# A change to a kernel

A Trainium2 kernel in raw Bass. Each change is traced through the code before it is run; then its result is given, and at the end why.

## The inputs

The reference program's inputs, by name, type and shape:

~~~text
x: float32 [4, 1024, 256]
ctx_1024: float32 [4, 77, 256]
L0_xattn_Wq: float32 [256, 1024]
L0_xattn_bq: float32 [1024]
L0_xattn_Wk: float32 [256, 1024]
L0_xattn_bk: float32 [1024]
L0_xattn_Wv: float32 [256, 1024]
L0_xattn_bv: float32 [1024]
L0_xattn_Wo: float32 [1024, 256]
L0_xattn_bo: float32 [256]
L0_xattn_gamma: float32 [256]
L0_xattn_beta: float32 [256]
L0_ffn_Wg: float32 [256, 32]
L0_ffn_W1: float32 [32, 256, 128]
L0_ffn_W2: float32 [32, 128, 256]
L0_ffn_W3: float32 [32, 256, 128]
L0_ffn_Ws1: float32 [256, 256]
L0_ffn_Ws2: float32 [256, 256]
L0_ffn_Ws3: float32 [256, 256]
~~~

## The kernel

This version passes the check below. Parts that the changes do not touch are left out, as marked.

~~~python
import itertools
from contextlib import ExitStack
import concourse.bass as bass
from concourse import mybir
F32 = mybir.dt.float32
BF16 = mybir.dt.bfloat16
U8 = mybir.dt.uint8
I32 = mybir.dt.int32
U32 = mybir.dt.uint32
ALU = mybir.AluOpType
ACT = mybir.ActivationFunctionType
AX = mybir.AxisListType.X
P = 128
BANK = 512
# ... lines 15 to 17 left out
def attention_moe_kernel(nc, x, ctx, Wq, bq, Wk, bk, Wv, bv, Wo, bo, gamma, beta,
                         Wg, W1, W2, W3, Ws1, Ws2, Ws3, out):
    B, S, D = x.shape
    SK = ctx.shape[1]
# ... lines 22 to 24 left out
    E, _, H = W1.shape
    HS = Ws1.shape[1]
    TOPK = 4
    EPS_LN, EPS_ATT = 1e-5, 1e-3
    T = B * S
# ... lines 30 to 35 left out
    HB = BANK // SK
    SB = -(-NH // HB)
    TG = 4
    GT = TG * P
    NT = T // P
    NG = NT // TG
    CAP = 4 * T * TOPK // E
    REG = CAP + P
    DUMMY = E * REG
    FILLER = DUMMY + P
    TRASH = FILLER + P
    ROW = D + 2 * E
    Y_AT, W_AT = D, D + E
    NX = 8
    BLOCKS = -(-((T * TOPK + E * (P - 1)) // P) // NX) * NX
# ... lines 51 to 55 left out
    YPAIRS = TOPK * T
# ... lines 57 to 62 left out
    assert YPAIRS == NT * GT and NG == 2 * B and KC == 2 and HS == 2 * P and H == P and SB == 3 and BLOCKS <= 2 * P and TG * D == E * E and P % E == 0 and E & (E - 1) == 0
    xt = x.rearrange("b s d -> (b s) d")
    ot = out.rearrange("b s d -> (b s) d")
    lists = nc.dram_tensor("expert_lists", [TRASH + P, ROW], F32, kind="Internal").ap()
    xn2T_d = nc.dram_tensor("xn2T_d", [NG, P, KC * GT], F32, kind="Internal").ap()
    x2_d = nc.dram_tensor("x2_d", [T, D], F32, kind="Internal").ap()
    y_d = nc.dram_tensor("y_d", [YROWS, D], F32, kind="Internal").ap()
    with ExitStack() as stack:
        def sb(name, shape, dt=F32, scope=stack):
            return scope.enter_context(nc.sbuf_tensor(name, shape, dt))
# ... lines 73 to 79 left out
        A = avo[:, :, 0:KC * HK].rearrange("p b (k n) -> p k b n", k=KC)
        VO = avo[:, :, KC * HK:AVO].rearrange("p b (c n) -> p b c n", c=CK)
        MIDDLE = (a_at + (B - 1) * AVO) // EW
        wq_sb = big[:, 0:KC * HD].rearrange("p (k n) -> p k n", k=KC)
        xs = [big[:, KC * HD:KC * HD + TG * D].rearrange("p (t d) -> p t d", t=TG)]
        assert KC * HD + TG * D <= a_at and a_at + B * AVO <= E * EW
# ... lines 86 to 92 stand in the diff
        block_i = sb("block_i", [P, 2])
        block_m = sb("block_m", [P, 2], I32)
        block_e = sb("block_e", [P, 2], I32)
        ln1 = sb("ln1", [P, NT, 2])
        ln1g = sb("ln1g", [P, 2, TG, 2])
        wg = sb("wg", [P, KC, E])
# ... lines 99 to 103 left out
        filler = sb("filler", [P, ROW])
        dummy_rows = sb("dummy_rows", [P, ROW])
        pair = sb("pair", [P, TG, TOPK])
        before_sum = sb("before_sum", [P, 2, E], BF16)
# ... lines 108 to 139 left out
        sg = sm[:, 0, 0:KC * GT].rearrange("p (k n) -> p k n", k=KC)
        sh = sm[:, 1, 0:KC * GT].rearrange("p (k n) -> p k n", k=KC)
# ... lines 142 to 153 left out
        p1 = ExitStack()
        xnT = sb("xnT", [P, 2, KC, P], scope=p1)
        nmax = sb("nmax", [P, 2, NH], scope=p1)
        ssum = sb("ssum", [P, 2, NH], scope=p1)
        sinv = sb("sinv", [P, 2, NH], scope=p1)
        res = sb("res", [P, TG, D], scope=p1)
        scaled = sb("scaled", [P, TG, D], scope=p1)
        xres = sb("xres", [P, 2, TG, D], scope=p1)
        x2 = sb("x2", [P, 2, TG, D], scope=p1)
        rows = sb("rows", [P, 2, TG, ROW], scope=p1)
        xn2T = sb("xn2T", [P, KC, GT], scope=p1)
        st2 = sb("st2", [P, TG, 6], scope=p1)
        mv2 = sb("mv2", [P, TG, 2], scope=p1)
        nw2 = sb("nw2", [P, 4, TG], scope=p1)
        st3 = sb("st3", [P, TG, 6], scope=p1)
        mv3 = sb("mv3", [P, TG, 2], scope=p1)
        nw3 = sb("nw3", [P, 4, TG], scope=p1)
        nmr3 = sb("nmr3", [P, TG], scope=p1)
        logits = sb("logits", [P, TG, E], scope=p1)
        lmax = sb("lmax", [P, TG], scope=p1)
# ... lines 174 to 191 stand in the diff
        nupto = scaled[:, :, :].rearrange("p t d -> p (t d)").rearrange("p (e f) -> p e f", e=E)
        p1.close()
        xblk = sb("xblk", [P, NX, ROW])
        xbT = sb("xbT", [P, 2, KC, P])
        eg = sb("eg", [P, 2, P])
        eh = sb("eh", [P, NH4, P])
# ... lines 198 to 201 left out
        final_at = RING * TOPK * TG * D
        gate_at = final_at + RING * TG * D
        assert gate_at + 2 * KC * GT <= E * EW
        ysum = big[:, 0:final_at].rearrange("p (i t k d) -> p i t k d", i=RING, k=TOPK, t=TG)
        final = big[:, final_at:gate_at].rearrange("p (i t d) -> p i t d", i=RING, t=TG)
        sg_end = big[:, gate_at:gate_at + KC * GT].rearrange("p (k n) -> p k n", k=KC)
        sh_end = [x.rearrange("p (k n) -> p k n", k=KC)
                  for x in (big[:, gate_at + KC * GT:gate_at + 2 * KC * GT], early[:, 1, :, :].rearrange(as_k))]
# ... lines 210 to 217 left out
        def head_scores(h0, h1):
            at = h0 // HB * BANK + h0 % HB * SK
            return scores_ps[:, at:at + (h1 - h0) * SK]
        s = {n: sem(n) for n in """consts_raw consts upto_raw upto_ready
            ld_ctx ld_bias ld_wq ld_wk ld_wk2 ld_wv ld_wo ld_bc ld_small weights ld_base zeroed filled dummy_filled
            p0_psum p0_act p0_dve bo_h_ready bq_ready voT_padded wq_shift_ready wq_shifted
            ln1_stats ln1_aggr ln1_step ln1_ready ln1g_ready pad_ready
            xn_ready xt_psum xnT_sbuf scores_psum nmax_ready exped inverted probs_ready
# ... lines 226 to 233 stand in the diff
            ysum_step""".split()}
        ld_xs = [sem(f"ld_xs{i}") for i in range(NXS)]
        ld_xin = [sem(f"ld_xin{t}") for t in range(TG)]
        ld_xres = [sem(f"ld_xres{p}") for p in range(2)]
        lists_ready = [sem(f"lists_ready{p}") for p in range(2)]
        x2_stored = [sem(f"x2_stored{p}") for p in range(2)]
# ... lines 240 to 247 left out
        def wait(eng, name, n):
            if not isinstance(n, int) or n > 0:
                eng.wait_ge(s[name] if isinstance(name, str) else name, n)
        def counter(eng, name, first, by):
            due = eng.alloc_register(f"due_{name}")
            eng.reg_mov(due, first)
            def wait_due(n):
                if isinstance(n, int):
                    wait(eng, name, n)
                else:
                    eng.wait_ge(s[name], due)
                    eng.reg_add(due, due, by)
            return wait_due
        def ago(j, p, d):
            return j + (p - d) // 2, (p - d) % 2
        def live(j, p):
            return not isinstance(j, int) or 0 <= 2 * j + p < NG
        def tile_ago(j, p, t, d):
            return (*ago(j, p, -((t - d) // TG)), (t - d) % TG)
        def num(j, p, t=None):
            return j * 2 + p if t is None else j * (2 * TG) + (p * TG + t)
        def wrap(n, size):
            return n % size
        def phase1(eng, step, first=1):
# ... lines 272 to 276 left out
            with eng.Fori(first, NG // 2) as j:
# ... lines 278 to 283 left out
        def turns(eng, stages, order, n, load_turn=None):
# ... lines 285 to 292 left out
            with eng.Fori(1, BLOCKS // n) as i:
                turn(i, range(n), lambda q, lag: False)
            turn(BLOCKS // n, range(LAG), lambda q, lag: q >= lag)
        def packed_table(eng, name, row, n):
            assert n // PACK % 2 == 0
            regs = [eng.alloc_register(f"{name}{k}") for k in range(2)]
            def load_turn(i):
                values = {0: eng.snap(regs[0], min_val=0, max_val=2 ** 31 - 1)} if not isinstance(i, int) or i else {}
                def of_block(q):
                    w, byte = (q + PACK) // PACK, (q + PACK) % PACK
                    if w not in values:
                        eng.reg_load([regs[w % 2]], tabp[row:row + 1, bass.ds(i * (n // PACK) + w, 1)])
                        values[w] = eng.snap(regs[w % 2], min_val=0, max_val=2 ** 31 - 1)
# ... lines 306 to 335 left out
        def p0_moved(eng, *qs):
            for e in ("act", "dve"):
                last = max((moved_by[e].index(q) for q in qs if mover[q] == e), default=None)
                if last is not None:
                    eng.wait_ge(s["p0_" + e], last + 1)
        def p0_bank(q):
            return bank(banks[q])
        def phase0_over(eng):
            eng.wait_ge(s["ln1_ready"], 1)
            eng.wait_ge(s["p0_act"], len(moved_by["act"]))
            eng.wait_ge(s["p0_dve"], len(moved_by["dve"]))
        def phase1_over(eng):
            for p in range(2):
# ... lines 349 to 355 stand in the diff
            regs = [eng.alloc_register(f"fill{parts[0][0]}_{k}") for k in range(max(e1 - e0 for e0, e1 in parts))]
            for e0, e1 in parts:
                eng.reg_load(regs[:e1 - e0], fill_at[0:1, e0:e1])
                for r in regs[:e1 - e0]:
                    at = eng.snap(r, min_val=0, max_val=DUMMY - P)
                    eng.dma_start(lists[bass.ds(at, P), :].rearrange("(a b) n -> a (b n)", a=16),
                                  lists[FILLER:FILLER + P, :].rearrange("(a b) n -> a (b n)", a=16)
                                  ).then_inc(s["filled"], 16)
        sums_upto = list(itertools.accumulate(TOPK if g < MID else TOPK - 1 for g in range(NG)))
        def summed(eng, g):
            if g < MID:
                eng.wait_ge(s["ysum_step"], sums_upto[g])
            else:
                eng.wait_ge(s["z_added"], 2 * (g + 1))
# ... lines 370 to 373 left out
        def _(sp):
            def load_w(w_sb, w, name):
                sp.dma_start(w_sb, w.rearrange("(k p) n -> p k n", p=P)).then_inc(s[name], 16)
            def load_xs(g):
                if g >= NXS:
                    sp.wait_ge(s["ln1_stats"], (g - NXS + 1) * TG)
                sp.dma_start(xs[g % NXS], xt[g * GT:(g + 1) * GT, :].rearrange("(t p) d -> p t d", p=P)
# ... lines 381 to 406 left out
            def load_experts(e0, e1, name):
                for k in range(KC):
                    for i, w in enumerate((W1, W3)):
                        at = (2 * k + i) * H
                        sp.dma_start(ew[:, e0:e1, at:at + H], w[e0:e1, k * P:(k + 1) * P, :].rearrange("e p n -> p e n")
# ... lines 412 to 416 left out
            def step(j, p, t):
# ... lines 418 to 422 left out
                jn, pn = ago(j, p, -1)
# ... lines 424 to 426 left out
                if live(j, p):
                    sp.dma_start(y_d[bass.ds(num(j, p, t) * GT, GT), :].rearrange("(p r) d -> p r d", p=P),
                                 zero[:, :].unsqueeze(1).to_broadcast([P, TG, D])).then_inc(s["zeroed"], 16)
                if t == 2 and live(j, p):
                    wait(sp, "x2_ready", num(*ago(j, p, 1)) * TG)
                    sp.dma_start(xres[:, p, :, :], xt[bass.ds(num(j, p) * GT, GT), :]
                                 .rearrange("(t p) d -> p t d", p=P)).then_inc(ld_xres[p], 16)
                if t == 3 and live(*ago(j, p, 1)):
                    jh, ph = ago(j, p, 1)
                    wait(sp, "x2_ready", (num(jh, ph) + 1) * TG)
                    sp.dma_start(x2_d[bass.ds(num(jh, ph) * GT, GT), :].rearrange("(t p) d -> p t d", p=P),
                                 x2[:, ph, :, :]).then_inc(x2_stored[ph], 16)
                if t == 1 and live(*ago(j, p, 2)):
                    jh, ph = ago(j, p, 2)
# ... lines 441 to 455 left out
            def load_x2g(g):
                sp.dma_start(x2g[g], x2_d[g * GT:(g + 1) * GT, :].rearrange("(p t) d -> p t d", p=P)
# ... lines 458 to 469 left out
            def store_base(g):
                wait(sp, "z_added", (g + 1) * 2)
                sp.dma_start(x2_d[g * GT:(g + 1) * GT, :].rearrange("(p t) d -> p t d", p=P), x2g[g]
# ... lines 473 to 496 left out
            def load_turn(i):
# ... lines 498 to 501 left out
                for q in range(NX):
                    at = sp.snap(first_row[q], min_val=0, max_val=DUMMY)
                    wait(sp, "eo_ready", (i - 1) * NX + (q + 1))
                    sp.dma_start(xblk[:, q, :], lists[bass.ds(at, P), :]).then_inc(ld_x[q], 16)
# ... lines 506 to 512 left out
            with sp.Fori(2, NG + 2) as i:
                load_turn(i)
                sp.dma_start(base[:, bass.ds((i - 2) * TG, TG), :], x2_d[bass.ds((i - 2) * GT, GT), :]
# ... lines 516 to 525 left out
            def load_y(g):
                if g >= RING:
                    summed(sp, g - RING)
                sp.dma_start(ysum[:, g % RING, :, :, :], y_d[g * GT * TOPK:(g + 1) * GT * TOPK, :]
                             .rearrange("(p t k) d -> p t k d", t=TG, k=TOPK)).then_inc(ld_y[g % RING], 16)
            def store_final(g):
                summed(sp, g)
                sp.dma_start(ot[g * GT:(g + 1) * GT, :].rearrange("(p t) d -> p t d", p=P), final[:, g % RING, :, :]
# ... lines 534 to 543 left out
        def _(pool):
            kw = dict(allow_small_or_imprecise_dtypes=True)
            raw = [pool.memset(ident[:, :], 0.0),
# ... lines 547 to 549 left out
                   pool.memset(before_sum[:, :, :], 0.0),
                   pool.iota(iota_e[:, :], [[1, E]], base=0, channel_multiplier=0, **kw),
# ... lines 552 to 556 left out
                   pool.iota(pair[:, :, :], [[P * TOPK, TG], [1, TOPK]], base=0, channel_multiplier=TOPK, **kw),
# ... lines 558 to 561 left out
            for rows_sb, at in ((filler, YPAIRS), (dummy_rows, YPAIRS + E * P)):
                pool.iota(rows_sb[:, Y_AT:W_AT], [[P, E]], base=at, channel_multiplier=1, **kw).then_inc(s["consts_raw"], 1)
# ... lines 564 to 567 left out
            pool.wait_ge(s["consts_raw"], len(raw) + 4)
            pool.memset(zero[:, :], 0.0).then_inc(s["consts"], 1)
            def mark_upto():
                phase0_over(pool)
                pool.memset(upto[:, :, :], 1.0).then_inc(s["upto_raw"], 1)
                pool.wait_ge(s["upto_raw"], 1)
                pool.affine_select(out=upto[:, :, :], in_=upto[:, :, :], compare_op=ALU.is_ge, fill=0.0, base=0,
                                   pattern=[[1, E], [-1, E]], channel_multiplier=0).then_inc(s["upto_ready"], 1)
                pool.wait_ge(s["ld_bc"], 32)
            slots_due = counter(pool, "slot_ready", 2, 1)
            def scatter_rows(jh, ph, first, last):
                for i in range(first, last):
                    tt, k = i // TOPK, i % TOPK
                    pool.indirect_dma_start(
                        out=lists, out_offset=bass.IndirectOffsetOnAxis(ap=slot[:, ph, tt, k:k + 1], axis=0),
                        in_=rows[:, ph, tt, :], in_offset=None).then_inc(lists_ready[ph], 16)
            def step(j, p, t):
                if isinstance(j, int) and num(j, p, t) == TG:
# ... lines 586 to 596 stand in the diff
                    pool.tensor_tensor(e3, e3, sinv[:, t % 2, :].unsqueeze(2).to_broadcast([P, NH, SK]), ALU.mult
                                       ).then_inc(s["probs_ready"], 1)
                if t == 0 and live(*ago(j, p, 1)):
                    jx, px = ago(j, p, 1)
                    wait(pool, ld_xres[px], (jx + 1) * 16)
                    pool.tensor_tensor(xres[:, px, :, :], xres[:, px, :, :],
# ... lines 603 to 609 stand in the diff
            outputs_due = counter(pool, "eo_ready", NX + 1, 1)
            def scatter_block(i, q):
                wait(pool, "yrow_ready", i * NX + (q + 1))
                outputs_due(i * NX + (q + 1))
                pool.indirect_dma_start(
                    out=y_d, out_offset=bass.IndirectOffsetOnAxis(ap=yrow[:, q:q + 1], axis=0),
# ... lines 616 to 621 left out
        def p0_copy(eng, dst, src, bias=None):
            if eng == "act":
# ... lines 624 to 628 left out
            return nc.vector.tensor_scalar(dst, src, bias, None, ALU.add)
# ... lines 630 to 655 left out
        def _(act):
# ... lines 657 to 677 left out
            def take_pos(jr, pr):
                g = num(jr, pr)
                wait(act, "slot_e_ready", g)
                wait(act, "prefix_psum", g + 1)
                nc.scalar.activation(pos[:, :, :].rearrange("p t e -> p (t e)"), m_ps[:, 0:TG * E], ACT.Copy
                                     ).then_inc(s["pos_sbuf"], 1)
# ... lines 684 to 689 left out
            def exp_logits(jr, pr):
                wait(act, "lshifted", num(jr, pr) + 1)
                nc.scalar.activation(lexp[:, :, :], lexp[:, :, :], ACT.Exp).then_inc(s["lexped"], 1)
            def make_rows(jr, pr, tiles):
                for tt in tiles:
                    wait(act, lists_ready[pr], jr * (16 * TG * TOPK))
                    wait(act, "nmr3_ready", num(jr, pr) + 1)
                    nc.scalar.activation(rows[:, pr, tt, 0:D], x2[:, pr, tt, :], ACT.Identity,
                                         scale=nw3[:, 2, tt:tt + 1], bias=nmr3[:, tt:tt + 1]
                                         ).then_inc(s["rows_ready"], 1)
# ... lines 700 to 722 left out
            for q in moved_by["act"]:
# ... lines 724 to 734 left out
                for t, at in enumerate(exps_at):
                    if q in at:
                        c = at.index(q)
# ... lines 738 to 745 left out
            def step(j, p, t):
                if isinstance(j, int) and 0 <= num(j, p, t) < 2:
                    return
                g1, g2 = ago(j, p, 1), ago(j, p, 2)
# ... lines 750 to 752 left out
                if t == 3 and live(*g2):
                    take_pos(*g2)
                if t == 0 and live(*g2):
                    move_xn2T(*g2, 0)
                if live(j, p):
                    move_xnT(jn, pn, tn)
                if t == 1 and live(*g2):
                    exp_logits(*g2)
                if live(j, p):
                    exp_scores(j, p, t)
                if t == 3 and live(*g1):
                    make_rows(*g1, (0, 1))
# ... lines 765 to 768 left out
                if t == 0 and live(*g2):
                    take_logits(*g2)
                if t == 3 and live(*g1):
                    make_rows(*g1, (2, 3))
# ... lines 773 to 783 left out
            last_group = NG // 2 - 1, 1
            shared_silu(1, 1)
            make_rows(*last_group, range(TG))
            move_xn2T(*last_group, 0)
            move_xn2T(*last_group, 1, o_ps)
            wait(act, "inverted", NT)
            nc.scalar.activation(ssum[:, 0, 0:1], zero[:, 0:1], ACT.Exp)
            take_logits(*last_group)
            exp_logits(*last_group)
            take_pos(*last_group)
# ... lines 794 to 811 left out
            def move_eo(b, q, e):
# ... lines 813 to 815 left out
                nc.scalar.activation(eo[:, x, :], bank(6 + q % 2)[:, 0:D], ACT.Copy,
                                     scale=xblk[:, x, bass.ds(e + W_AT, 1)]).then_inc(s["eo_ready"], 1)
# ... lines 818 to 822 left out
        def rsqrt(dve, name, base, var, eps, w):
            def after(i):
                dve.wait_ge(s[name], base + i)
            nc.vector.tensor_scalar(w[:, 0, :], var, eps, None, ALU.add).then_inc(s[name], 1)
# ... lines 827 to 830 left out
            nc.vector.tensor_scalar(w[:, 2, :].bitcast(I32), w[:, 1, :].bitcast(I32), -1.0, float(RSQRT_SEED),
                                    ALU.mult, ALU.add).then_inc(s[name], 1)
            for k in range(NEWTON):
                after(3 + 3 * k)
                nc.vector.tensor_tensor(w[:, 3, :], w[:, 2, :], w[:, 2, :], ALU.mult).then_inc(s[name], 1)
                after(4 + 3 * k)
                nc.vector.scalar_tensor_tensor(w[:, 1, :], w[:, 3, :], -0.5, w[:, 0, :], ALU.mult, ALU.mult
                                               ).then_inc(s[name], 1)
                after(5 + 3 * k)
                nc.vector.scalar_tensor_tensor(w[:, 2, :], w[:, 1, :], 1.5, w[:, 2, :], ALU.add, ALU.mult
                                               ).then_inc(s[name], 1)
        @block.vector
        def _(dve):
# ... lines 844 to 850 left out
            def shift_wq():
                dve.wait_ge(s["p0_act"], moved_by["act"].index(("wq", HP - 1)) + 1)
                dve.wait_ge(s["bq_ready"], 1)
                nc.vector.scalar_tensor_tensor(wq_shift[:, :], wq_sum[:, :], -1.0 / D, bq_d[:, :], ALU.mult, ALU.add
                                               ).then_inc(s["wq_shift_ready"], 1)
                dve.wait_ge(s["wq_shift_ready"], 1)
                for j in range(HP):
                    nc.vector.tensor_scalar(wqT[:, j, :], wqT[:, j, :], wq_shift[:, j:j + 1], None, ALU.add
                                            ).then_inc(s["wq_shifted"], 1)
            nc.vector.memset(voT[:, :, HK:HKP], 0.0).then_inc(s["voT_padded"], 1)
            def norm1(half):
# ... lines 862 to 870 left out
                nc.vector.scalar_tensor_tensor(w[:, 3, :], mean, -1.0, w[:, 2, :], ALU.mult, ALU.mult
                                               ).then_inc(s["ln1_step"], 1)
                dve.wait_ge(s["ln1_step"], done + RSQRT_OPS + 2)
                nc.vector.tensor_scalar(of_half[:, :, 1], w[:, 3, :], 1.0, None, ALU.add).then_inc(s["ln1_ready"], 1)
            def group_ln1(j, p):
# ... lines 876 to 878 left out
                nc.vector.tensor_scalar(ln1g[:, p, :, :], ln1[:, bass.ds(wrap(num(j, p), NG) * TG, TG), :], 1.0, None, ALU.mult
                                        ).then_inc(s["ln1g_ready"], 1)
            def maxima(j, p, t):
                n = num(j, p, t)
                wait(dve, "exped", (n - 1) * SB)
                for i, (h0, h1) in enumerate(((0, 2 * HB), (2 * HB, NH))):
# ... lines 885 to 889 left out
                    nc.vector.tensor_reduce(mx.rearrange("p (b h) -> p b h", b=2) if i == 0 else mx, sc, AX, ALU.max,
# ... lines 891 to 898 left out
            for q in products:
                if q == ("k", 1):
                    p0_moved(dve, ("bias",))
                    nc.vector.tensor_scalar(bq_d[:, :], biasT[:, 0:HP], 1.0 / D, None, ALU.mult
                                            ).then_inc(s["bq_ready"], 1)
                    nc.vector.tensor_scalar(bo_h[:, :], biasT[:, 3 * HP:NB], 1.0 / NH, None, ALU.mult
# ... lines 905 to 931 left out
            res_stats_due = counter(dve, "res_stats", 4 * TG, TG)
            x2_stats_due = counter(dve, "x2_stats", 4 * TG, TG)
            probs_due = counter(dve, "prob_ready", 3, 1)
            tops_due = counter(dve, "top_ready", 3 * TG, TG)
# ... lines 936 to 940 left out
            def second_center(jh, ph):
                g = num(jh, ph)
                for t in range(TG):
                    wait(dve, "mv2_ready", g * TG + (t + 1))
                    wait(dve, "x2_ready", (g - 1) * TG + (t + 1))
                    nc.vector.scalar_tensor_tensor(scaled[:, t, :], res[:, t, :], mv2[:, t, 0:1], gamma_b[:, :],
                                                   ALU.subtract, ALU.mult).then_inc(s["scaled_ready"], 1)
            def second_scale(jh, ph):
                g = num(jh, ph)
                wait(dve, "mv2_ready", (g + 1) * TG)
                rsqrt(dve, "ln2_step", g * RSQRT_OPS, mv2[:, :, 1], EPS_ATT, nw2)
            def residual(jh, ph):
# ... lines 953 to 955 left out
                for t in range(TG):
                    wait(dve, "scaled_ready", g * TG + (t + 1))
                    wait(dve, x2_stored[ph], jh * 16)
                    wait(dve, "rows_ready", (g - 1) * TG)
                    nc.vector.scalar_tensor_tensor(x2[:, ph, t, :], scaled[:, t, :], nw2[:, 2, t:t + 1],
                                                   xres[:, ph, t, :], ALU.mult, ALU.add).then_inc(s["x2_ready"], 1)
# ... lines 962 to 969 left out
            def third_scale(jh, ph):
                g = num(jh, ph)
                wait(dve, "rows_ready", g * TG)
# ... lines 973 to 975 left out
                nc.vector.scalar_tensor_tensor(nmr3[:, :], mv3[:, :, 0], -1.0, nw3[:, 2, :], ALU.mult, ALU.mult
                                               ).then_inc(s["nmr3_ready"], 1)
            def over_e(a):
                return a.unsqueeze(2).to_broadcast([P, TG, E])
            def shift_logits(jh, ph):
                g = num(jh, ph)
                wait(dve, "logits_sbuf", g + 1)
                nc.vector.tensor_reduce(lmax[:, :], logits[:, :, :], AX, ALU.max).then_inc(s["lmax_ready"], 1)
                wait(dve, "lmax_ready", g + 1)
                nc.vector.tensor_tensor(lexp[:, :, :], logits[:, :, :], over_e(lmax[:, :]), ALU.subtract
                                        ).then_inc(s["lshifted"], 1)
            def choose(jh, ph):
                g = num(jh, ph)
                wait(dve, "lexped", g + 1)
                nc.vector.tensor_reduce(lsum[:, :], lexp[:, :, :], AX, ALU.add).then_inc(s["lsum_ready"], 1)
# ... lines 991 to 998 stand in the diff
                tops_due((g + 1) * TG)
                for t in range(TG):
                    nc.vector.max_index(topi[:, t, :], top[:, t, :], prob[:, t, :]).then_inc(s["topi_ready"], 1)
            def mark(jh, ph):
                g = num(jh, ph)
# ... lines 1004 to 1054 stand in the diff
                                        ).then_inc(s["picked_ready"], 1)
                wait(dve, "picked_ready", g + 1)
                nc.vector.tensor_reduce(slotf[:, :, :], picked[:, :, :, :], AX, ALU.add).then_inc(s["slotf_ready"], 1)
                wait(dve, "slotf_ready", g + 1)
                nc.vector.tensor_scalar(slot[:, ph, :, :], slotf[:, :, :], trash_p[:, 0:1], None, ALU.add
# ... lines 1060 to 1066 stand in the diff
                    shift_logits(*g2)
                if live(j, p):
                    maxima(j, p, t)
                if isinstance(j, int) and num(j, p) == 0:
                    stats1(NXS + 2 * (t - 2))
# ... lines 1072 to 1080 stand in the diff
                    choose(*g2)
                    mark(*g2)
                if t == 2 and live(*g1):
                    second_center(*g1)
                    second_scale(*g1)
# ... lines 1086 to 1093 stand in the diff
                    wait(dve, "scaled_ready", m + 1 - TG)
                    wait(dve, "out_psum", m + 1)
                    nc.vector.tensor_tensor(res[:, tm, :], o_ps[:, 0:D], xn[:, tm, :], ALU.add
                                            ).then_inc(s["res_ready"], 1)
                    wait(dve, "res_ready", m + 1)
                    nc.vector.bn_stats(st2[:, tm, :], res[:, tm, :]).then_inc(s["res_stats"], 1)
                if t == 0 and live(*g2):
                    g = num(*g2)
                    wait(dve, "xn2T_stored", g * 16)
                    wait(dve, "xn2T_psum", g * 2 + 2)
                    nc.vector.tensor_copy(xn2T[:, :, 2 * P:4 * P], m_ps.rearrange("p (k n) -> p k n", k=KC)
# ... lines 1105 to 1110 stand in the diff
                    third_norm(*g1)
            phase1(dve, step, 2)
            drain(step, 0, 1)
            def shared_gate(g, c):
                wait(dve, "z_psum", (g if g <= MID else g - 1) * 2)
                wait(dve, "s_silu", g * 2 + (c + 1))
                sg_in, sh_out = (sg, sh) if g < MID else (sg_end, sh_end[g % 2])
                nc.vector.tensor_tensor(sh_out[:, c, :], sg_in[:, c, :], bank(2 + c), ALU.mult).then_inc(s["s_gated"], 1)
            def add_shared(g):
                wait(dve, ld_x2g[g % 2], 32 if g != 1 else 16)
                for half in range(2):
                    wait(dve, "z_psum", g * 2 + (half + 1))
# ... lines 1123 to 1136 stand in the diff
            shared_gate(1, 0)
            add_shared(0)
            shared_gate(1, 1)
# ... lines 1140 to 1146 stand in the diff
                tab_ops[0] += 1
                dve.wait_ge(s["tab_step"], tab_ops[0])
# ... lines 1149 to 1156 stand in the diff
            tab_op(nc.vector.memset(tabp[:, :], 0))
            tab_op(nc.vector.tensor_scalar(nblk_i[:, 0, :], count[:, :], float(P - 1), None, ALU.add))
            tab_op(nc.vector.tensor_scalar(nblk_i[:, 1, :], nblk_i[:, 0, :], P.bit_length() - 1, None,
                                           ALU.logical_shift_right))
            tab_op(nc.vector.tensor_copy(nblk[:, :], nblk_i[:, 1, :]))
            dve.wait_ge(s["upto_ready"], 1)
            tab_op(nc.vector.tensor_tensor(nupto[:, :, :], upto[:, :, :],
                                           nblk[:, :].unsqueeze(1).to_broadcast([P, E, E]), ALU.mult))
            tab_op(nc.vector.tensor_reduce(blocks_upto[:, :], nupto[:, :, :], AX, ALU.add))
            shared_gate(3, 0)
            tab_op(nc.vector.tensor_tensor(past[:, :, :], blocks_upto[:, :].unsqueeze(1).to_broadcast([P, 2, E]),
                                           block_i[:, :].unsqueeze(2).to_broadcast([P, 2, E]), ALU.is_le))
            tab_op(nc.vector.tensor_tensor(pastn[:, :, :], past[:, :, :],
                                           nblk[:, :].unsqueeze(1).to_broadcast([P, 2, E]), ALU.mult))
            expert, first, at, row, row1, past_end, turn_e, turned = (tabw[:, i, :] for i in range(8))
            tab_op(nc.vector.tensor_reduce(expert, past[:, :, :], AX, ALU.add))
            tab_op(nc.vector.tensor_reduce(first, pastn[:, :, :], AX, ALU.add))
            tab_op(nc.vector.tensor_tensor(at, block_i[:, :], first, ALU.subtract))
            tab_op(nc.vector.tensor_scalar(row, expert, float(REG), None, ALU.mult))
            tab_op(nc.vector.scalar_tensor_tensor(row1, at, float(P), row, ALU.mult, ALU.add))
            tab_op(nc.vector.tensor_scalar(tabf[:, :, 0], row1, float(DUMMY), None, ALU.min))
            tab_op(nc.vector.tensor_scalar(tabf[:, :, 1], expert, float(E - 1), None, ALU.min))
            tab_op(nc.vector.tensor_scalar(past_end, expert, float(E), None, ALU.is_ge))
            tab_op(nc.vector.tensor_scalar(block_e[:, :], block_m[:, :], E - 1, None, ALU.bitwise_and))
            tab_op(nc.vector.tensor_copy(turn_e, block_e[:, :]))
            tab_op(nc.vector.tensor_tensor(turned, past_end, turn_e, ALU.mult))
# ... lines 1183 to 1192 left out
            def move_block(b, q, e):
# ... lines 1194 to 1202 left out
                nc.vector.tensor_copy(yrow[:, x:x + 1], xblk[:, x, bass.ds(e + Y_AT, 1)]).then_inc(s["yrow_ready"], 1)
            def gate(b, q, _):
                wait(dve, "eo_psum", b + (1 - NH4))
                wait(dve, "eg_ready", b + 1)
                nc.vector.tensor_tensor(eh[:, q % NH4, :], eg[:, q % 2, :], bank(2 + q % 2)[:, P:2 * P], ALU.mult
                                        ).then_inc(s["eh_ready"], 1)
            turns(dve, {0: move_block, AT_UP: gate}, (0, AT_UP), NX, packed_table(dve, "of_w3", 2, NX))
            def sum_group(g):
                p = g % RING
                terms = [base[:, g * TG:(g + 1) * TG, :]] if g < MID else []
                terms += [ysum[:, p, :, k, :] for k in range(TOPK)]
                wait(dve, ld_y[p], (g // RING + 1) * 16)
                so_far, done = terms[0], sums_upto[g] - len(terms) + 1
                for n, term in enumerate(terms[1:]):
# ... lines 1217 to 1222 left out
                    nc.vector.tensor_tensor(out_sb, term, so_far, ALU.add).then_inc(s["ysum_step"], 1)
                    so_far = out_sb
                if g >= MID:
                    wait(dve, "ysum_step", sums_upto[g])
                    wait(dve, stored[p], g // RING * 16)
                    for half in range(2):
                        wait(dve, "z_psum", g * 2 + (half + 1))
                        nc.vector.tensor_tensor(final[:, p, 2 * half:2 * half + 2, :],
                                                bank(z_bank(g) + half).rearrange("p (t d) -> p t d", t=2),
                                                so_far[:, 2 * half:2 * half + 2, :], ALU.add).then_inc(s["z_added"], 1)
# ... lines 1233 to 1250 left out
        def _(pe):
# ... lines 1252 to 1345 left out
            def transpose_rows(jr, pr, half, ps=m_ps):
                for tt in range(2):
                    for k in range(KC):
                        last = transpose(ps[:, (k * 2 + tt) * P:(k * 2 + tt + 1) * P],
                                         rows[:, pr, half * 2 + tt, k * P:(k + 1) * P])
# ... lines 1351 to 1356 left out
            def step(j, p, t):
# ... lines 1358 to 1362 left out
                jh, ph = ago(j, p, 1)
                j2, p2 = ago(j, p, 2)
                if t == 2 and live(j2, p2):
                    wait(pe, "earlier_ready", num(j2, p2))
                    wait(pe, "logits_sbuf", num(j2, p2) + 1)
                    wait(pe, "mask_ready", num(j2, p2) + 1)
                    for tt in range(TG):
                        counts = m_ps[:, tt * E:(tt + 1) * E]
                        mm(counts, before[:, :], mask[:, tt, :], start=True, stop=False)
                        for earlier in range(tt):
                            mm(counts, onesb[:, :], mask[:, earlier, :], start=False, stop=False)
                        last = mm(counts, onesb[:, :], before_sum[:, p2, :], start=False, stop=True)
                    last.then_inc(s["prefix_psum"], 1)
                if t == 0 and live(j2, p2):
                    wait(pe, "pos_sbuf", num(j2, p2))
                    wait(pe, "rows_ready", num(j2, p2) * TG + 2)
                    transpose_rows(j2, p2, 0)
# ... lines 1380 to 1394 left out
                if t == 0 and live(j2, p2):
                    wait(pe, "xn2T_sbuf", num(j2, p2) * 2 + 1)
                    wait(pe, "rows_ready", num(j2, p2) * TG + 4)
                    transpose_rows(j2, p2, 1)
                if live(jm, pm):
                    transpose_probs(jm, pm, tm)
                if t == 0 and live(j2, p2):
                    wait(pe, "xn2T_sbuf", num(j2, p2) * 2 + 2)
# ... lines 1403 to 1438 left out
            def last_rows():
                wait(pe, "pos_sbuf", NG - 1)
                wait(pe, "rows_ready", (NG - 1) * TG + 2)
                transpose_rows(NG // 2 - 1, 1, 0)
                wait(pe, "res_ready", NT)
                wait(pe, "rows_ready", NG * TG)
# ... lines 1445 to 1460 left out
            pe.wait_ge(s["earlier_ready"], NG)
            mm(o_ps[:, 0:E], onesb[:, :], before_sum[:, NG % 2, :], start=True, stop=True
# ... lines 1463 to 1532 left out
~~~

## The check

Each version is built for the chip and then run in the instruction-level simulator with its race detector on. The run must end, and the outputs must be finite and agree with the reference within bounds. A version can fail by a data race, a semaphore race, a deadlock, NaN or inf, wrong values, a read of memory that it has not written, or a refusal by the build. The simulator fills memory that was never written with NaN and refuses most reads of bytes that still belong to an earlier tile.

## Change 1, to the kernel above

~~~diff
--- before.py
+++ after.py
@@ -86,7 +86,7 @@
         ident = sb("ident", [P, P])
         before = sb("before", [P, P], BF16)
         onesb = sb("onesb", [P, P], BF16)
-        iota_e = sb("iota_e", [P, E])
+        iota_e = sb("iota_e", [P, E], BF16)
         region = sb("region", [P, E])
         region0 = sb("region0", [P, E])
         trash_p = sb("trash_p", [P, 1])
@@ -174,18 +174,19 @@
         lsum = sb("lsum", [P, TG], scope=p1)
         linv = sb("linv", [P, TG], scope=p1)
         lexp = sb("lexp", [P, TG, E], scope=p1)
-        prob = sb("prob", [P, TG, E], scope=p1)
         top = sb("top", [P, TG, 8], scope=p1)
         topi = sb("topi", [P, TG, 8], U32, scope=p1)
-        topf = sb("topf", [P, TG, TOPK], scope=p1)
-        onehot = sb("onehot", [P, TG, TOPK, E], scope=p1)
+        topf = sb("topf", [P, TG, TOPK], BF16, scope=p1)
+        onehot = sb("onehot", [P, TG, TOPK, E], BF16, scope=p1)
+        mask2 = sb("mask2", [P, TG, 2, E], BF16, scope=p1)
         mask = sb("mask", [P, TG, E], BF16, scope=p1)
-        gsum = sb("gsum", [P, E], scope=p1)
+        gsum2 = sb("gsum2", [P, 2, E], BF16, scope=p1)
+        gsum = sb("gsum", [P, E], BF16, scope=p1)
+        choice2 = sb("choice2", [P, TG, E], BF16, scope=p1)
+        choice = sb("choice", [P, TG, E], BF16, scope=p1)
         pos = sb("pos", [P, TG, E], scope=p1)
-        valid = sb("valid", [P, TG, E], scope=p1)
         base_e = sb("base_e", [P, TG, E], scope=p1)
         slot_e = sb("slot_e", [P, TG, E], scope=p1)
-        pairs_e = sb("pairs_e", [P, TG, TOPK, E], scope=p1)
         picked = sb("picked", [P, TG, TOPK, E], scope=p1)
         slotf = sb("slotf", [P, TG, TOPK], scope=p1)
         slot = sb("slot", [P, 2, TG, TOPK], U32, scope=p1)
@@ -226,8 +227,8 @@
             pt_psum pT_sbuf out_psum res_ready res_stats mv2_ready scaled_ready ln2_step xb_ready x2_ready
             x2_stats mv3_ready ln3_step nmr3_ready rows_ready xn2T_psum xn2T_sbuf xn2T_stored
             logits_psum logits_sbuf lmax_ready lshifted lexped lsum_ready linv_ready prob_ready top_ready topi_ready
-            topf_ready onehot_ready mask_ready gsum_ready earlier_ready prefix_psum pos_sbuf valid_ready base_ready
-            slot_e_ready picked_ready slotf_ready slot_ready pairs_e_ready rows_of_y_ready pair_ready weights_ready
+            topf_ready onehot_ready mask2_ready mask_ready gsum2_ready gsum_ready earlier_ready prefix_psum pos_sbuf base_ready
+            slot_e_ready picked_ready slotf_ready slot_ready choice2_ready choice_ready rows_of_y_ready pair_ready
             count_psum tab_step fill_ready tab_psum tab_ready
             s_psum s_silu s_gated z_psum z_added
             xbT_psum xbT_sbuf eh_psum eg_ready eh_ready w1_ready w3_ready yrow_ready eo_psum eo_ready
@@ -349,7 +350,7 @@
                 eng.wait_ge(lists_ready[p], 16 * TG * TOPK * NG // 2)
                 eng.wait_ge(x2_stored[p], 16 * NG // 2)
             eng.wait_ge(s["xn2T_stored"], 16 * NG)
-            eng.wait_ge(s["weights_ready"], NG)
+            eng.wait_ge(s["prob_ready"], NG)
             eng.wait_ge(s["xnT_sbuf"], NT + 1)
         SP_FILLS, ACT_FILLS = 21, 26
         def fill_lists(eng, parts):
@@ -586,11 +587,7 @@
                     mark_upto()
                 jh, ph = ago(j, p, 3)
                 if t == 0 and live(jh, ph):
-                    wait(pool, "rows_ready", (num(jh, ph) + 1) * TG)
-                    wait(pool, "rows_of_y_ready", num(jh, ph) + 1)
-                    wait(pool, "weights_ready", num(jh, ph) + 1)
-                    slots_due(num(jh, ph) + 1)
-                    scatter_rows(jh, ph, 0, 6 if live(j, p) else 1)
+                    scatter_rows(jh, ph, 4, 7 if live(j, p) else 5)
                 if live(j, p):
                     wait(pool, "inverted", num(j, p, t) + 1)
                     e3 = sm[:, t % 2, 0:HK].rearrange("p (h k) -> p h k", h=NH)
@@ -603,7 +600,14 @@
                                        beta_b[:, :].unsqueeze(1).to_broadcast([P, TG, D]), ALU.add
                                        ).then_inc(s["xb_ready"], 1)
                 if t < 3 and live(jh, ph):
-                    scatter_rows(jh, ph, *((6 if live(j, p) else 1, 9), (9, 13), (13, 16))[t])
+                    scatter_rows(jh, ph, *((7 if live(j, p) else 5, 8), (8, 12), (12, 16))[t])
+                j2, p2 = ago(j, p, 2)
+                if t == 3 and live(j2, p2):
+                    wait(pool, "rows_ready", (num(j2, p2) + 1) * TG)
+                    wait(pool, "rows_of_y_ready", num(j2, p2) + 1)
+                    wait(pool, "prob_ready", num(j2, p2) + 1)
+                    slots_due(num(j2, p2) + 1)
+                    scatter_rows(j2, p2, 0, 4)
             phase1(pool, step, 2)
             drain(step, 0, 2 * TG + 2)
             pool.wait_ge(s["zeroed"], 16 * NT)
@@ -991,8 +995,9 @@
                 wait(dve, "lsum_ready", g + 1)
                 nc.vector.reciprocal(linv[:, :], lsum[:, :]).then_inc(s["linv_ready"], 1)
                 wait(dve, "linv_ready", g + 1)
-                nc.vector.tensor_tensor(prob[:, :, :], lexp[:, :, :], over_e(linv[:, :]), ALU.mult
-                                        ).then_inc(s["prob_ready"], 1)
+                wait(dve, lists_ready[ph], jh * (16 * TG * TOPK))
+                prob = rows[:, ph, :, W_AT:ROW]
+                nc.vector.tensor_tensor(prob, lexp[:, :, :], over_e(linv[:, :]), ALU.mult).then_inc(s["prob_ready"], 1)
                 probs_due(g + 1)
                 for t in range(TG):
                     nc.vector.max(top[:, t, :], prob[:, t, :]).then_inc(s["top_ready"], 1)
@@ -1004,51 +1009,52 @@
                 wait(dve, "topi_ready", (g + 1) * TG)
                 nc.vector.tensor_copy(topf[:, :, :], topi[:, :, 0:TOPK]).then_inc(s["topf_ready"], 1)
                 wait(dve, "topf_ready", g + 1)
-                nc.vector.tensor_tensor(onehot[:, :, :, :].rearrange("p t k e -> p (t k) e"),
-                                        iota_e[:, :].unsqueeze(1).to_broadcast([P, TG * TOPK, E]),
-                                        topf[:, :, :].rearrange("p t k -> p (t k)").unsqueeze(2)
-                                        .to_broadcast([P, TG * TOPK, E]), ALU.is_equal).then_inc(s["onehot_ready"], 1)
-                wait(dve, "onehot_ready", g + 1)
-                with nc.allow_low_precision(reason="sums of at most one 1"):
-                    nc.vector.tensor_reduce(mask[:, :, :], onehot[:, :, :, :].rearrange("p t k e -> p t e k"), AX,
-                                            ALU.add).then_inc(s["mask_ready"], 1)
-                wait(dve, "mask_ready", g + 1)
-                wait(dve, "prefix_psum", g)
-                nc.vector.tensor_reduce(gsum[:, :], mask[:, :, :].rearrange("p t e -> p e t"), AX, ALU.add
-                                        ).then_inc(s["gsum_ready"], 1)
-                wait(dve, "gsum_ready", g + 1)
-                nc.vector.tensor_tensor(before_sum[:, 1 - ph, :], before_sum[:, ph, :], gsum[:, :], ALU.add
-                                        ).then_inc(s["earlier_ready"], 1)
-            def label_pairs(jh, ph):
-                g = num(jh, ph)
-                wait(dve, "pair_ready", g)
-                nc.vector.tensor_tensor(pairs_e[:, :, :, :].rearrange("p t k e -> p (t k) e"),
-                                        onehot[:, :, :, :].rearrange("p t k e -> p (t k) e"),
-                                        pair[:, :, :].rearrange("p t k -> p (t k)").unsqueeze(2)
-                                        .to_broadcast([P, TG * TOPK, E]), ALU.mult).then_inc(s["pairs_e_ready"], 1)
-                wait(dve, "pairs_e_ready", g + 1)
-                nc.vector.tensor_scalar(pair[:, :, :], pair[:, :, :], float(GT * TOPK), None, ALU.add).then_inc(s["pair_ready"], 1)
+                with nc.allow_low_precision(reason="whole numbers below 256"):
+                    nc.vector.tensor_tensor(onehot[:, :, :, :].rearrange("p t k e -> p (t k) e"),
+                                            iota_e[:, :].unsqueeze(1).to_broadcast([P, TG * TOPK, E]),
+                                            topf[:, :, :].rearrange("p t k -> p (t k)").unsqueeze(2)
+                                            .to_broadcast([P, TG * TOPK, E]), ALU.is_equal).then_inc(s["onehot_ready"], 1)
+                    wait(dve, "onehot_ready", g + 1)
+                    nc.vector.tensor_tensor(mask2[:, :, :, :], onehot[:, :, 0:2, :], onehot[:, :, 2:4, :], ALU.add
+                                            ).then_inc(s["mask2_ready"], 1)
+                    wait(dve, "mask2_ready", g + 1)
+                    wait(dve, "prefix_psum", g)
+                    nc.vector.tensor_tensor(mask[:, :, :], mask2[:, :, 0, :], mask2[:, :, 1, :], ALU.add
+                                            ).then_inc(s["mask_ready"], 1)
+                    wait(dve, "mask_ready", g + 1)
+                    nc.vector.tensor_tensor(gsum2[:, :, :], mask[:, 0:2, :], mask[:, 2:4, :], ALU.add
+                                            ).then_inc(s["gsum2_ready"], 1)
+                    wait(dve, "gsum2_ready", g + 1)
+                    nc.vector.tensor_tensor(gsum[:, :], gsum2[:, 0, :], gsum2[:, 1, :], ALU.add
+                                            ).then_inc(s["gsum_ready"], 1)
+                    wait(dve, "gsum_ready", g + 1)
+                    nc.vector.tensor_tensor(before_sum[:, 1 - ph, :], before_sum[:, ph, :], gsum[:, :], ALU.add
+                                            ).then_inc(s["earlier_ready"], 1)
             def label_rows(jh, ph):
                 g = num(jh, ph)
-                wait(dve, "pairs_e_ready", g + 1)
+                with nc.allow_low_precision(reason="whole numbers below 256"):
+                    wait(dve, "onehot_ready", g + 1)
+                    nc.vector.scalar_tensor_tensor(choice2[:, :, :], onehot[:, :, 2, :], 2.0, onehot[:, :, 1, :],
+                                                   ALU.mult, ALU.add).then_inc(s["choice2_ready"], 1)
+                    wait(dve, "choice2_ready", g + 1)
+                    nc.vector.scalar_tensor_tensor(choice[:, :, :], onehot[:, :, 3, :], 3.0, choice2[:, :, :],
+                                                   ALU.mult, ALU.add).then_inc(s["choice_ready"], 1)
+                wait(dve, "choice_ready", g + 1)
+                wait(dve, "pair_ready", g)
                 wait(dve, lists_ready[ph], jh * (16 * TG * TOPK))
-                with nc.allow_low_precision(reason="whole numbers, sums of one of them and zeros"):
-                    nc.vector.tensor_reduce(rows[:, ph, :, Y_AT:W_AT],
-                                            pairs_e[:, :, :, :].rearrange("p t k e -> p t e k"), AX, ALU.add
-                                            ).then_inc(s["rows_of_y_ready"], 1)
-                nc.vector.tensor_tensor(rows[:, ph, :, W_AT:ROW], prob[:, :, :], mask[:, :, :], ALU.mult
-                                        ).then_inc(s["weights_ready"], 1)
+                nc.vector.tensor_tensor(rows[:, ph, :, Y_AT:W_AT], choice[:, :, :], over_e(pair[:, :, 0]), ALU.add
+                                        ).then_inc(s["rows_of_y_ready"], 1)
+                wait(dve, "rows_of_y_ready", g + 1)
+                nc.vector.tensor_scalar(pair[:, :, :], pair[:, :, :], float(GT * TOPK), None, ALU.add).then_inc(s["pair_ready"], 1)
             def place(jh, ph):
                 g = num(jh, ph)
                 wait(dve, "pos_sbuf", g + 1)
-                nc.vector.tensor_scalar(valid[:, :, :], pos[:, :, :], float(CAP), None, ALU.is_lt
-                                        ).then_inc(s["valid_ready"], 1)
                 nc.vector.tensor_tensor(base_e[:, :, :], pos[:, :, :],
                                         region[:, :].unsqueeze(1).to_broadcast([P, TG, E]), ALU.add
                                         ).then_inc(s["base_ready"], 1)
                 wait(dve, "base_ready", g + 1)
-                nc.vector.tensor_tensor(slot_e[:, :, :], base_e[:, :, :], valid[:, :, :], ALU.mult
-                                        ).then_inc(s["slot_e_ready"], 1)
+                nc.vector.scalar_tensor_tensor(slot_e[:, :, :], pos[:, :, :], float(CAP), base_e[:, :, :], ALU.is_lt, ALU.mult
+                                               ).then_inc(s["slot_e_ready"], 1)
                 wait(dve, "slot_e_ready", g + 1)
                 nc.vector.tensor_tensor(picked[:, :, :, :], onehot[:, :, :, :],
                                         slot_e[:, :, :].unsqueeze(2).to_broadcast([P, TG, TOPK, E]), ALU.mult
@@ -1060,7 +1066,7 @@
                                         ).then_inc(s["slot_ready"], 1)
             def step(j, p, t):
                 n = num(j, p, t)
-                g1, g2, g3 = (ago(j, p, d) for d in (1, 2, 3))
+                g1, g2 = (ago(j, p, d) for d in (1, 2))
                 if isinstance(j, int) and 0 <= n < 2:
                     return
                 if t == 1 and live(*g2):
@@ -1072,9 +1078,6 @@
                     stats1(NXS + 2 * (t - 2) + 1)
                 if isinstance(j, int) and n == TG:
                     norm1(1)
-                if t == 0 and live(*g3):
-                    label_rows(*g3)
-                    place(*g3)
                 if t == 1 and live(*ago(j, p, -1)) and live(j, p):
                     group_ln1(*ago(j, p, -1))
                 if t == 1 and live(*g2):
@@ -1086,8 +1089,8 @@
                     residual(*g1)
                 if t == 3 and live(*g1):
                     third_scale(*g1)
-                if t == 3 and live(*g2):
-                    label_pairs(*g2)
+                if t == 3 and live(*g2) or t == 1 and live(*g2) and not live(j, p):
+                    label_rows(*g2)
                 jm, pm, tm = tile_ago(j, p, t, 2)
                 if live(jm, pm):
                     m = num(jm, pm, tm)
@@ -1105,6 +1108,8 @@
                                           ).then_inc(s["xn2T_sbuf"], 1)
                 if live(j, p):
                     invert(j, p, t)
+                if t == 3 and live(*g2):
+                    place(*g2)
                 if t == 1 and live(*g1):
                     second_norm(*g1)
                 if t == 2 and live(*g1):
@@ -1123,14 +1128,12 @@
                     to = x2g[g][:, 2 * half:2 * half + 2, :].rearrange("p t d -> p (t d)")
                     nc.vector.tensor_tensor(to, to, bank(4 + half), ALU.add).then_inc(s["z_added"], 1)
             before_last, last_group = (NG // 2 - 1, 0), (NG // 2 - 1, 1)
-            label_pairs(*before_last)
-            label_rows(*before_last)
             dve.wait_ge(s["pt_psum"], NT * 3)
+            second_center(*last_group)
+            place(*before_last)
             shared_gate(0, 0)
-            place(*before_last)
+            second_scale(*last_group)
             shared_gate(0, 1)
-            second_center(*last_group)
-            second_scale(*last_group)
             residual(*last_group)
             third_norm(*last_group)
             third_scale(*last_group)
@@ -1140,7 +1143,8 @@
             shift_logits(*last_group)
             choose(*last_group)
             mark(*last_group)
-            label_pairs(*last_group)
+            label_rows(*last_group)
+            place(*last_group)
             tab_ops = [0]
             def tab_op(ins):
                 ins.then_inc(s["tab_step"], 1)
@@ -1149,8 +1153,6 @@
             dve.wait_ge(s["count_psum"], 1)
             tab_op(nc.vector.tensor_scalar(count[:, :], o_ps[:, 0:E], float(CAP), None, ALU.min))
             nc.vector.tensor_tensor(fill_at[:, :], count[:, :], region0[:, :], ALU.add).then_inc(s["fill_ready"], 1)
-            label_rows(*last_group)
-            place(*last_group)
             shared_gate(2, 0)
             shared_gate(2, 1)
             add_shared(1)
~~~

### Trace

1. Hunks in order.
 - `iota_e` becomes BF16 [P, E].
 - Pool of phase 1 tensors: `prob`, `valid`, `pairs_e` go; `mask2`, `gsum2`, `choice2`, `choice` come; `topf`, `onehot`, `gsum` become BF16.
 - Semaphores: `valid_ready`, `pairs_e_ready`, `weights_ready` go; `mask2_ready`, `gsum2_ready`, `choice2_ready`, `choice_ready` come.
 - `phase1_over`: `prob_ready` replaces `weights_ready`.
 - GpSimd `step`: the scatter of a group now starts at t == 3 of the step two groups later (`ago(j, p, 2)`, entries 0 to 4); entries 4 to 16 stay at `ago(j, p, 3)`.
 - `choose`: probabilities go straight into `rows[:, ph, :, W_AT:ROW]`.
 - `mark`, `label_rows`: the one-hot reductions become additions; in `place` the compare and the multiplication become one `scalar_tensor_tensor`; `label_pairs` is gone.
 - VectorE `step` and tail: `label_rows` and `place` run a step earlier.

2. Space and dtype. `TG * D == E * E` with KC == 2 fits D = 256 and E = 32. Removed per partition: 512 + 512 + 2048, plus 1024 from `onehot` and small savings. Added: 512 + 128 + 256 + 256. The total shrinks. Values 0..31, 0/1 and 0..3 are exact in BF16, and the arithmetic additions sit in `allow_low_precision`. The `topi` copy into `topf` is a plain cast.

3. Is dropping the mask from the weights a value change? A row is scattered only to its four chosen experts, and the reader is `scale=xblk[:, x, bass.ds(e + W_AT, 1)]`, which reads the column of its own expert. The unmasked probability is the same there. For the output row, `choice` is 1·onehot1 + 2·onehot2 + 3·onehot3, which is k at the chosen expert, and `pair[:, :, 0]` + k equals the old `pair[..., k]`. The values agree.

4. Could `choose(g)` overwrite `rows` weights that a scatter is still reading? It waits `lists_ready[ph], jh * (16 * TG * TOPK)`, the full count of every earlier scatter of that parity. No scatter of group g can be issued yet, since that needs `prob_ready` g + 1. That wait closes the question.

5. `mask` is now rewritten only after `wait(dve, "prefix_psum", g)`, so TensorE has finished with group g − 1. `before_sum[:, 1 - ph, :]` is written after the same wait. `slot[:, ph]` is rewritten after `label_rows` of the same group, which waits for the full `lists_ready[ph]`, so the older scatter has finished reading it.

6. Does `place(g)` at t == 3 of step g + 2 deadlock? It needs `pos_sbuf` g + 1, from `take_pos` at ScalarE's t == 3 before `exp_scores`. That needs `prefix_psum` g + 1 from TensorE's t == 2, which needs `mask_ready` g + 1 from VectorE's t == 1, and `slot_e_ready` g from the previous `place`. The printed lines close no cycle.

7. The tail. `drain(step, 0, 1)` on VectorE must reach t == 1, because `choose` of group NG − 2 has no other call. There `not live(j, p)` calls `label_rows` for NG − 2, and `place(*before_last)` follows. The last group gets both calls explicitly. No group is missed or doubled.

8. Now the moved scatter. It guards itself with `rows_ready`, `rows_of_y_ready`, `prob_ready` at group + 1, then `slots_due(num(j2, p2) + 1)`. The last is a counter: for an integer n it waits n, otherwise it waits the register `due` and adds `by`, ignoring the argument. Its declaration, untouched, is `slots_due = counter(pool, "slot_ready", 2, 1)`. Is its first value still right?

9. `phase1(pool, step, 2)` puts j from 2 in `with eng.Fori(first, NG // 2) as j`. Before the change the first call in the loop was at j = 2, p = 0 with `ago(j, p, 3)`: j + (0 − 3)//2 = 0, p = 1, group 1, needing `slot_ready` 2. The constant 2 matched. Now it is `ago(j, p, 2)`: j = 1, p = 0, group 2, needing 3. A cross-check is `probs_due = counter(dve, "prob_ready", 3, 1)`, called for `g2` in a loop also starting at 2: first value 3. The stale 2 is one too low.

10. By hand. j = 2, p = 0, t = 3: group 2, waits 2, needs 3. j = 2, p = 1: group 3, waits 3, needs 4. Each later loop turn is one short as well. In the integer prologue and the drain the argument is used, so those waits are right.

11. Does another wait cover it? `rows_of_y_ready` g + 1 comes from `label_rows`, which VectorE issues before `place`. The step's `inverted` wait comes from `invert(j, p, t)`, also before `place`. `rows_ready` and `prob_ready` are earlier still. So GpSimd can issue `indirect_dma_start` with `ap=slot[:, ph, tt, k:k + 1]` for tt = 0 while VectorE is still running `base_e`, `slot_e`, `picked`, `slotf` and the write `tensor_scalar(slot[:, ph, :, :], ...)`. Engines run independently and only semaphores order them, as the Trainium skill states in its architecture overview. Nothing orders that write against the descriptor generator's read.

12. What would the read find? Slots of group g − 2, the same parity, so initialised bytes: old addresses rather than NaN. Rows would also land on old list entries. This is an unordered read and write of SBUF, met before any comparison of outputs.

13. Does the loop run at all? `NG == 2 * B`, so the loop covers j = 2 to B − 1 and needs B of at least 3. The inputs list `x` as [4, 1024, 256], so B is 4. The kernel keeps register counters such as `slots_due` and `probs_due` for this loop, which points to a nonempty one.

14. `phase1_over` with `prob_ready` instead of `weights_ready`: `lists_ready` in full covers the rows and labels. It adds no fault.

15. Weighing. Values, space, buffer reuse and the VectorE tail hold. The counter start of `slots_due` is stale by one, on every trip of the loop, and no other wait covers the slot write. The forecast is an unordered access between VectorE's write of `slot` and the scatter's read, reported as a data race; wrong values would follow only if it went unreported.

Verdict before the run: it fails with a data race (chance of passing: 5 in 100).

### Result

The version failed with a data race.

~~~text
RaceCondition: Single-core race (core 0)
WRITE(slot) without proper synchronization with prior op READ(slot) that updates lists_ready0 to 272, but this WRITE only waited on lists_ready0 >= 256.
Prior Instruction I-1459 :  PL DMACopy out=[dt.float32@expert_lists_set:[[320, 70016], [1, 320]]] in=[dt.float32@rows_set:[[2560, 128], [1, 320]], dt.uint32@slot_set:[[32, 128], [1, 1]], R[Pool_last_index_1457]] queue=qPoolDynamic mode=Copy oob_is_err=True cce_op=AluOpType.bypass single_packet=False ant_dge_precooked=False  update:S[lists_ready0]+=16
Current Instruction I-5603 : DVE TensorScalarPtr wait:S[slotf_ready]>=R[DVE_tmp_5302] out=[dt.uint32@slot_set:[[32, 128], [1, 16]]] in=[dt.float32@slotf_set:[[16, 128], [1, 16]], dt.float32@trash_p_set:[[1, 128], [1, 1]]] op0=AluOpType.add reverse0=False op1=AluOpType.bypass reverse1=False apply_transpose=False is_tensor_scalar_addr=False is_scalar_tensor_tensor=False is_tensor_tensor_scan=False negate_second_output=False  update:S[slot_ready]++1
~~~

## Trying a fix

Steps 9 and 10 found this fault. The 272 is the READ's: `lists_ready0` after group 2's first scatter. The 256 is the WRITE's wait, jh = 1 in `label_rows`. A repair can make the loop's first `slots_due` wait for 3; the counter's declaration alone sets that.

~~~diff
--- before.py
+++ after.py
@@ -576,5 +576,5 @@
                                    pattern=[[1, E], [-1, E]], channel_multiplier=0).then_inc(s["upto_ready"], 1)
                 pool.wait_ge(s["ld_bc"], 32)
-            slots_due = counter(pool, "slot_ready", 2, 1)
+            slots_due = counter(pool, "slot_ready", 3, 1)
             def scatter_rows(jh, ph, first, last):
                 for i in range(first, last):
~~~

With first value 3 and step 1, group g of the loop waits for `slot_ready` g + 1, so every scatter follows the write of its slots. Waiting longer could close a cycle, but `place(g)` needs only older scatters of its parity, and the integer calls are unchanged. No space is added. The main risk is a second fault in the left-out lines of the drain or tail, which the first race hid. Chance of passing: 87 in 100.

The patched version passed the check.

The run confirms, in the simulator, that starting the counter at 3 cures the fault; the patched version was not run on a chip. Each loop scatter now waits for its own group's slots, so no order beyond the need is added and no part of the change is given up. The forecast's "`place(g)` needs only older scatters of its parity" is too narrow: it also waits `pos_sbuf` g + 1. The printed code shows no other place to mend.

## Why change 1 failed

The deciding rule comes from the code's `counter`: in a loop it ignores its argument and waits on `due`, so its first value must fit the first loop trip. Before the change that trip served group 1, and the constant 2 protected it. The Trainium skill adds, in its architecture overview, that engines are ordered only by semaphores. On a chip the scatter could use group 0's old addresses and put rows in the wrong places; not run.

The trace in hindsight. The forecast was right, by the real cause. Steps 9 to 11 decided it, and they hold. Recounted, the group indices, the 2-against-3 and 3-against-4 pairs and the byte sums of step 2 hold. Step 7 rested on the left-out body of `drain`; B, which step 13 needs, is 4 by the list of inputs. The race message settles that the loop runs. The pass of the patched version settles, for the simulator, that the values, the tail and the absence of a deadlock hold.

To carry over. When a change alters which group a call that waits through a register counter serves on the first loop trip, recompute the counter's first value for that trip, because the call's argument is ignored in the loop.
